# Step offsets of the score pipeline in the rounds of the sums, and the point where its hidden-activation tiles are allocated

A Trainium2 kernel in Tile, reviewed for correctness before it was run.

## The reference

~~~python
import numpy as np
import jax
import jax.numpy as jnp
def _softmax(x, axis=-1):
    return jax.nn.softmax(x, axis=axis)
def _gelu(x):
    return jax.nn.gelu(x, approximate=True)
def _silu(x):
    return jax.nn.silu(x)
def _sigmoid(x):
    return jax.nn.sigmoid(x)
def _layernorm(x, axis=-1, eps=1e-05):
    m = jnp.mean(x, axis=axis, keepdims=True)
    v = jnp.var(x, axis=axis, keepdims=True)
    return (x - m) / jnp.sqrt(v + eps)
def _scatter_add(tgt, idx, src, axis=0):
    return tgt.at[idx].add(src)
def _segment_sum(src, seg, n):
    return jax.ops.segment_sum(src, seg, n)
kernel_name = 'mk_gnn_resnorm_d1_gnn_r8_8e77fd'
def setup_inputs(seed: int=0):
    np.random.seed(seed)
    _w = jnp.asarray
    def _rec_inputs():
        import jax
        import jax.numpy as jnp
        _gk = jax.random.key(seed)
        x = -0.000202 + 1 * jax.random.normal(jax.random.fold_in(_gk, 1), (12500, 128), jnp.float32)
        _s = jax.random.randint(jax.random.fold_in(_gk, 2), (200000,), 0, 12500, jnp.int32)
        _d = jax.random.randint(jax.random.fold_in(_gk, 3), (200000,), 0, 12500, jnp.int32)
        _loop = jnp.arange(12500, dtype=jnp.int32)
        src = jnp.concatenate([_s, _d, _loop])
        dst = jnp.concatenate([_d, _s, _loop])
        _o = jnp.argsort(dst, stable=True)
        src = src[_o]
        dst = dst[_o]
        edge_attr_64 = -5.3897e-05 + 0.999841 * jax.random.normal(jax.random.fold_in(_gk, 11), (412500, 64), jnp.float32)
        return (x, src, dst, edge_attr_64)
    x, src, dst, edge_attr_64 = _rec_inputs()
    def _L0_gnn_setup():
        import jax, jax.numpy as jnp
        import numpy as np
        N, E, D, DE, H = (6250, 50000, 128, 64, 8)
        EPS = 1e-05
        SLOPE = 0.2
        key = jax.random.key(seed)
        ks = jax.random.split(key, 16)
        def lin(k, fan_in, fan_out):
            return (jax.random.normal(k, (fan_in, fan_out), jnp.float32) / np.sqrt(fan_in)).astype(jnp.float32)
        return {'node_features': jax.random.normal(ks[0], (N, D), jnp.float32), 'edge_features': jax.random.normal(ks[1], (E, DE), jnp.float32), 'Wn': lin(ks[2], D, D), 'bn': jnp.zeros((D,), jnp.float32), 'Wq': lin(ks[3], D, D), 'bq': jnp.zeros((D,), jnp.float32), 'Wk': lin(ks[4], D, D), 'bk': jnp.zeros((D,), jnp.float32), 'Wv': lin(ks[5], D, D), 'bv': jnp.zeros((D,), jnp.float32), 'We': lin(ks[6], DE, D), 'be': jnp.zeros((D,), jnp.float32), 'A1': lin(ks[7], 3 * D, D), 'b1': jnp.zeros((D,), jnp.float32), 'A2': lin(ks[8], D, H), 'b2': jnp.zeros((H,), jnp.float32), 'gamma': jnp.ones((D,), jnp.float32), 'beta': jnp.zeros((D,), jnp.float32), 'edge_index': jax.random.randint(ks[9], (2, E), 0, N, dtype=jnp.int32)}
    _L0_gnn_all = _L0_gnn_setup()
    _L0_gnn_in = {k: v for k, v in _L0_gnn_all.items() if k in ('Wn', 'bn', 'Wq', 'bq', 'Wk', 'bk', 'Wv', 'bv', 'We', 'be', 'A1', 'b1', 'A2', 'b2', 'gamma', 'beta')}
    del _L0_gnn_all
    return {'x': x, 'src': src, 'dst': dst, 'edge_attr_64': edge_attr_64, 'L0_gnn_Wn': _L0_gnn_in['Wn'], 'L0_gnn_bn': _L0_gnn_in['bn'], 'L0_gnn_Wq': _L0_gnn_in['Wq'], 'L0_gnn_bq': _L0_gnn_in['bq'], 'L0_gnn_Wk': _L0_gnn_in['Wk'], 'L0_gnn_bk': _L0_gnn_in['bk'], 'L0_gnn_Wv': _L0_gnn_in['Wv'], 'L0_gnn_bv': _L0_gnn_in['bv'], 'L0_gnn_We': _L0_gnn_in['We'], 'L0_gnn_be': _L0_gnn_in['be'], 'L0_gnn_A1': _L0_gnn_in['A1'], 'L0_gnn_b1': _L0_gnn_in['b1'], 'L0_gnn_A2': _L0_gnn_in['A2'], 'L0_gnn_b2': _L0_gnn_in['b2'], 'L0_gnn_gamma': _L0_gnn_in['gamma'], 'L0_gnn_beta': _L0_gnn_in['beta']}
def reference(x, src, dst, edge_attr_64, L0_gnn_Wn, L0_gnn_bn, L0_gnn_Wq, L0_gnn_bq, L0_gnn_Wk, L0_gnn_bk, L0_gnn_Wv, L0_gnn_bv, L0_gnn_We, L0_gnn_be, L0_gnn_A1, L0_gnn_b1, L0_gnn_A2, L0_gnn_b2, L0_gnn_gamma, L0_gnn_beta):
    import jax
    import jax.numpy as jnp
    def _L0_gnn_ref(node_features, edge_features, Wn, bn, Wq, bq, Wk, bk, Wv, bv, We, be, A1, b1, A2, b2, gamma, beta, edge_index):
        import jax, jax.numpy as jnp
        import numpy as np
        N, E, D, DE, H = (6250, 50000, 128, 64, 8)
        EPS = 1e-05
        SLOPE = 0.2
        num_nodes = node_features.shape[0]
        h = node_features @ Wn + bn
        q = node_features @ Wq + bq
        k = node_features @ Wk + bk
        v = node_features @ Wv + bv
        eh = edge_features @ We + be
        src, tgt = (edge_index[0], edge_index[1])
        attn_in = jnp.concatenate([q[src], k[tgt], eh], axis=-1)
        hmid = jax.nn.leaky_relu(attn_in @ A1 + b1, SLOPE)
        scores = jax.nn.leaky_relu(hmid @ A2 + b2, SLOPE)
        w = jax.nn.softmax(scores.mean(axis=-1), axis=0)
        out = jax.ops.segment_sum(w[:, None] * v[tgt], src, num_segments=num_nodes)
        y = h + out
        mu = y.mean(axis=-1, keepdims=True)
        var = y.var(axis=-1, keepdims=True)
        return gamma * (y - mu) / jnp.sqrt(var + EPS) + beta
    edge_index = jnp.stack([src, dst])
    x = _layernorm(x + _L0_gnn_ref(x, edge_attr_64, L0_gnn_Wn, L0_gnn_bn, L0_gnn_Wq, L0_gnn_bq, L0_gnn_Wk, L0_gnn_bk, L0_gnn_Wv, L0_gnn_bv, L0_gnn_We, L0_gnn_be, L0_gnn_A1, L0_gnn_b1, L0_gnn_A2, L0_gnn_b2, L0_gnn_gamma, L0_gnn_beta, edge_index), axis=-1)
    return x
_drawn_inputs = setup_inputs
def setup_inputs(seed=0):
    import zlib
    import numpy as np
    out = dict(_drawn_inputs(seed))
    spreads = {'L0_gnn_bn': (0.0, 0.1),
     'L0_gnn_bq': (0.0, 0.8),
     'L0_gnn_bk': (0.0, 0.8),
     'L0_gnn_bv': (0.0, 2.0),
     'L0_gnn_be': (0.0, 0.8),
     'L0_gnn_b1': (0.0, 0.8),
     'L0_gnn_b2': (0.0, 0.8),
     'L0_gnn_gamma': (1.0, 0.2),
     'L0_gnn_beta': (0.0, 0.1)}
    factors = {'edge_attr_64': 55.476,
     'L0_gnn_Wq': 64.0,
     'L0_gnn_Wk': 58.138,
     'L0_gnn_Wv': 64.0,
     'L0_gnn_We': 56.515,
     'L0_gnn_A1': 55.839,
     'L0_gnn_A2': 53.817}
    for name, (base, spread) in spreads.items():
        noise = np.random.default_rng([zlib.crc32(name.encode()), seed]).standard_normal(out[name].shape)
        drawn = base * np.exp(spread * noise) if base else spread * noise
        out[name] = jnp.asarray(drawn.astype(out[name].dtype))
    for name, factor in factors.items():
        out[name] = (out[name] * factor).astype(out[name].dtype)
    return out
~~~

## The kernel before

This version passed the check below.

Parts that the change does not touch are left out, as marked.

~~~python
from contextlib import ExitStack
import numpy as np
import concourse.bass as bass
import concourse.tile as tile
from concourse import bass_isa, mybir
from concourse._compat import with_exitstack
from concourse.masks import make_identity
FP = mybir.dt.float32
BF = mybir.dt.bfloat16
I32 = mybir.dt.int32
U8 = mybir.dt.uint8
HF = mybir.dt.float16
AF = mybir.ActivationFunctionType
ALU = mybir.AluOpType
AX = mybir.AxisListType
PSUM = bass.MemoryType.PSUM
DRAM = bass.MemoryType.DRAM
P = 128
D = 128
DE = 64
H = 8
EPS = 1e-5
SLOPE = 0.2
NB = 7
GT = 8
CG = 4
BLKS = 6
MORE = 2
XA = 3
SPAN = 42
PARTS = (60, 113, 153, 165), (225, 250), (297, 323), (363,), (403,)
NP = len(PARTS)
TABLE = (0, 1, 0, 0, 0)
ABOVE = (0, 0, 0, 7, 11)
NR = sum(map(len, PARTS))
PACE = 12
TABS = 2
WIDTH = 16
BLK = 4
HOLD = 7
LATE = 3
EARLY = 5
R = 4
WR = 260
CH = 104
class Plan:
    def __init__(self, n, e, nb, groups):
# ... lines 48 to 59 left out
        ]
        most = max(t + above for t, above in zip(self.tiles, ABOVE))
        assert TABLE[:TABS] == (0, 1) and not any(ABOVE[:TABS])
        assert all(t + a <= self.tiles[k] for t, a, k in zip(self.tiles, ABOVE, TABLE))
# ... lines 64 to 107 left out
):
# ... lines 109 to 111 left out
    T = src.shape[1]
    G = T // GT
    HALF = GT * P // 2
    const = ctx.enter_context(tc.tile_pool(name="gconst", bufs=1))
    dram = ctx.enter_context(tc.tile_pool(name="gdram", bufs=1, space=DRAM))
    tq = dram.tile([rows, D], FP, name="tq")
    tk = dram.tile([rows, D], FP, name="tk")
    tv = dram.tile([rows, D], FP, name="tv")
    acc = [dram.tile([rows + P, D], FP, name=f"acc{r}") for r in range(R)]
    srcI = const.tile([P, T], I32)
    nc.sync.dma_start(out=srcI, in_=src)
    nc.vector.tensor_scalar(srcI, srcI, rows - 1, None, op0=ALU.min)
    dstI = const.tile([P, T], I32)
    nc.sync.dma_start(out=dstI, in_=dst)
    ident = const.tile([P, P], FP)
    make_identity(nc, ident)
    below = const.tile([P, P], FP)
# ... lines 129 to 133 left out
    spare = const.tile([P, 1], FP)
    nc.gpsimd.iota(spare, pattern=[[0, 1]], base=rows, channel_multiplier=1,
                   allow_small_or_imprecise_dtypes=True)
    eps = const.tile([P, 1], FP)
    nc.vector.memset(eps, EPS)
    def row_bcast(ap, n, name):
        t = const.tile([P, n], FP, name=name)
# ... lines 141 to 145 left out
    A2s = const.tile([D, H], FP)
    nc.scalar.dma_start(out=A2s, in_=A2)
    We2 = const.tile([P, 2, D], FP)
    with tc.tile_pool(name="gprep", bufs=1) as prep, tc.tile_pool(
        name="gnodes", bufs=3
    ) as nodes, tc.tile_pool(name="gpprep", bufs=1, space=PSUM) as pprep, tc.tile_pool(
        name="gpnode", bufs=4, space=PSUM
    ) as pnode:
        zero = prep.tile([P, (nb + 1) * D], FP)
# ... lines 155 to 167 left out
        for g in range(nb // NB):
            xt = nodes.tile([D, NB, P], FP)
            nc.sync.dma_start(out=xt, in_=xT[:, g * NB : (g + 1) * NB, :])
            ns = nodes.tile([P, 4, NB, D], FP)
            for j in range(NB):
                pn = pnode.tile([P, 4 * D], FP)
# ... lines 174 to 184 left out
    srcF = const.tile([P, T], FP)
    nc.vector.tensor_copy(srcF, srcI)
    toSpare = const.tile([P, T], FP)
# ... lines 188 to 193 left out
    S = const.tile([P, T], FP)
    with tc.tile_pool(name="gea", bufs=3) as eap, tc.tile_pool(
        name="ggath", bufs=3
    ) as gp, tc.tile_pool(name="ghid", bufs=4) as hp, tc.tile_pool(
        name="gph", bufs=5, space=PSUM
    ) as php, tc.tile_pool(name="gpsc", bufs=2, space=PSUM) as pscp:
        for c0 in range(0, G, CG):
            ng = min(CG, G - c0)
            nt = ng * GT
            eat = eap.tile([P, CG, HALF], FP)
            nc.sync.dma_start(out=eat[:, :ng, :], in_=ea[:, c0 : c0 + ng, :])
            psc = pscp.tile([P, CG * GT, H], FP)
            for gi in range(ng):
                t0 = (c0 + gi) * GT
                qg = gp.tile([P, GT, D], FP)
                kg = gp.tile([P, GT, D], FP)
# ... lines 210 to 212 left out
                for h in range(2):
                    ph = php.tile([D, HALF], FP)
# ... lines 215 to 221 left out
                    low = hp.tile([D, HALF], FP)
                    nc.scalar.activation(low, ph, AF.Copy, scale=SLOPE)
                    hm = hp.tile([D, HALF], FP)
                    nc.vector.tensor_tensor(hm, ph, low, op=ALU.max)
                    for i in range(GT // 2):
                        nc.tensor.matmul(
                            psc[:, gi * GT + h * (GT // 2) + i, :],
                            hm[:, i * P : (i + 1) * P], A2s, start=True, stop=True,
                        )
            z = hp.tile([P, CG * GT, H], FP)
# ... lines 232 to 235 left out
            zl = hp.tile([P, CG * GT, H], FP)
# ... lines 237 to 248 left out
    mx = const.tile([P, 1], FP)
    nc.vector.tensor_reduce(mx, S, AX.X, ALU.max)
    mxa = const.tile([P, 1], FP)
    nc.gpsimd.partition_all_reduce(mxa, mx, P, bass_isa.ReduceOp.max)
    nmx = const.tile([P, 1], FP)
    nc.vector.tensor_scalar(nmx, mxa, -1.0 / H, None, op0=ALU.mult)
    sm = const.tile([P, 1], FP)
    nc.scalar.activation(S, S, AF.Exp, bias=nmx, scale=1.0 / H, accum_out=sm)
    sma = const.tile([P, 1], FP)
    nc.gpsimd.partition_all_reduce(sma, sm, P, bass_isa.ReduceOp.add)
    rs = const.tile([P, 1], FP)
    nc.vector.reciprocal(rs, sma)
    nc.vector.tensor_scalar(S, S, rs, None, op0=ALU.mult)
    with tc.tile_pool(name="gvg", bufs=3) as vp, tc.tile_pool(
        name="gsel", bufs=2 * GT + 2
    ) as sp, tc.tile_pool(name="gscr", bufs=2) as scrp, tc.tile_pool(
        name="gidx", bufs=3
    ) as ip, tc.tile_pool(name="gso", bufs=3) as op_, tc.tile_pool(
        name="gpT", bufs=4, space=PSUM
    ) as pTp, tc.tile_pool(name="gpo", bufs=4, space=PSUM) as pop:
        def front(g):
            vg = vp.tile([P, GT, D], FP)
            for i in range(GT):
                gather(vg[:, i, :], tv, dstI, g * GT + i)
            cnt = ip.tile([P, GT], FP)
            sels = []
            for q in range(GT // 4):
                pT = pTp.tile([P, 4, P], FP)
# ... lines 277 to 281 left out
                for i in range(4):
                    j = q * 4 + i
                    t = g * GT + j
                    sel = sp.tile([P, P], FP)
# ... lines 286 to 289 left out
                    scr = scrp.tile([P, P], FP)
# ... lines 291 to 296 left out
            mv = ip.tile([P, GT], FP)
# ... lines 298 to 300 left out
            idx = ip.tile([P, GT], I32)
            nc.vector.tensor_tensor(idx, mv, srcF[:, cols], op=ALU.add)
            return vg, sels, idx
        def back(g, vg, sels, idx):
            so = op_.tile([P, GT, D], FP)
            for q in range(GT // 4):
                po = pop.tile([P, 4, D], FP)
# ... lines 308 to 325 left out
    with tc.tile_pool(name="gfin", bufs=2) as fp, tc.tile_pool(name="gst", bufs=4) as stp:
        for g in range(nb // NB):
            bl = slice(g * NB, (g + 1) * NB)
            xs = fp.tile([P, NB, D], FP)
            nc.scalar.dma_start(out=xs, in_=x[:, bl, :])
            parts = fp.tile([P, R, NB, D], FP)
# ... lines 332 to 336 left out
            y = fp.tile([P, NB, D], FP)
            nc.vector.tensor_add(y, parts[:, 0, :, :], parts[:, 1, :, :])
            y2 = fp.tile([P, NB, D], FP)
# ... lines 340 to 342 left out
def first_layer(nc, prep, pprep, WqT, WkT, WeT, Wv, Wn, A1, bq, bk, be, bv, bn, b1, small=None):
    small = small or nc.sync
    A1s = prep.tile([D, 3, D], FP)
    nc.sync.dma_start(out=A1s, in_=A1.rearrange("(s k) d -> k s d", k=D))
    cols = prep.tile([D, 3], FP)
    for i, b in enumerate((bq, bk, be)):
        small.dma_start(out=cols[:, i : i + 1], in_=b)
    wT = prep.tile([D, 2, D], FP)
    nc.sync.dma_start(out=wT[:, 1, :], in_=WkT)
    nc.sync.dma_start(out=wT[:, 0, :], in_=WqT)
    b1_b = prep.tile([P, D], FP)
    small.dma_start(out=b1_b, in_=b1.to_broadcast([P, D]))
    bias = prep.tile([P, 4, D], FP)
# ... lines 356 to 358 left out
    W = prep.tile([D, 4, D], FP)
    nc.sync.dma_start(out=W[:, 2, :], in_=Wv)
    weT2 = prep.tile([D, 2, DE], FP)
# ... lines 362 to 364 left out
    pw = pprep.tile([P, 2, D], FP)
# ... lines 366 to 368 left out
    pe = pprep.tile([P, D], FP)
# ... lines 370 to 372 left out
    WeS = prep.tile([P, D], FP)
    nc.vector.tensor_copy(WeS, pe)
    pb = pprep.tile([P, D], FP)
# ... lines 376 to 382 left out
def two_norms(nc, fp, stp, y, xs, gamma_b, beta_b, eps, out, norms=None):
    def stats(y):
        mv = stp.tile([P, NB, 2], FP)
        for j in range(NB):
            st = stp.tile([P, 6], FP)
            nc.vector.bn_stats(st, y[:, j, :])
            nc.vector.bn_aggr(mv[:, j, :], st)
        sd = stp.tile([P, NB], FP)
        nc.scalar.activation(sd, mv[:, :, 1], AF.Sqrt, bias=eps)
        rstd = stp.tile([P, NB], FP)
        nc.vector.reciprocal(rstd, sd)
        return mv, rstd
    def normed(to, y, mv, rstd):
        if norms is not None:
            off = stp.tile([P, NB], FP)
# ... lines 398 to 413 left out
    n1 = fp.tile([P, NB, D], FP)
# ... lines 415 to 418 left out
    o = fp.tile([P, NB, D], FP)
# ... lines 420 to 424 left out
):
    nc = tc.nc
    nb = plan.nb
    T = src.shape[1]
    G = T // GT
    NBK = nb + 1
    EG = GT * P
    const = ctx.enter_context(tc.tile_pool(name="const", bufs=1))
    dram = ctx.enter_context(tc.tile_pool(name="dram", bufs=1, space=DRAM))
    qtab = dram.tile([P, nb, 2 * D], HF, name="qtab")
    kvtab = dram.tile([nb * P, 6 * D], BF, name="kvtab")
    htab = dram.tile([P, nb, D], FP, name="htab")
    xtab = dram.tile([P, nb, D], FP, name="xtab")
    atab = [dram.tile([P, nb, D], FP, name=f"atab{r}") for r in range(NR)]
    rtab = [dram.tile([plan.rows, WR], FP, name=f"rtab{k}") for k in range(TABS)]
    dtab = dram.tile([G, EG], U8, name="dtab")
    stab = dram.tile([G, 1], I32, name="stab")
    ident = const.tile([P, P], FP)
    make_identity(nc, ident)
    identB = const.tile([P, P], BF)
    nc.vector.tensor_copy(identB, ident)
    iotaE = const.tile([P, P, 4], BF)
    nc.gpsimd.iota(iotaE, pattern=[[1, P], [0, 4]], base=0, channel_multiplier=0,
                   allow_small_or_imprecise_dtypes=True)
    iotaP = const.tile([P, 1], FP)
    nc.gpsimd.iota(iotaP, pattern=[[0, 1]], base=0, channel_multiplier=1,
                   allow_small_or_imprecise_dtypes=True)
    eps = const.tile([P, 1], FP)
    nc.vector.memset(eps, EPS)
    fmax = max(plan.tiles[k] - plan.cap // P + max(plan.fill[k]) for k in range(TABS))
    zeros = dram.tile([P, fmax, WR], FP, name="zeros")
    empty = None
    def empties(pool):
        nonlocal empty
        empty = pool.tile([P, fmax, WR], FP, name="empty")
# ... lines 460 to 484 left out
    WeS = const.tile([P, D], FP)
    TM = max(min(BLK, WIDTH // t) * t for *_, t in plan.rounds)
    work = ctx.enter_context(ExitStack())
    pool = lambda name, bufs, **k: work.enter_context(tc.tile_pool(name=name, bufs=bufs, **k))
    hp = pool("hid", 5)
    Wqh, bias_qh, Wkv, bias_kv = (
        wts[:, 2 * D * i : 2 * D * (i + 1)].rearrange("k (s d) -> k s d", s=2)
        for wts in [hp.tile([D, 4 * P], FP, name="hm") for _ in range(2)] for i in range(2)
    )
    ng = nb // NB
    def kv_stages(pool, name, xt, j, m, sp, minus):
        own = {}
        def product():
            own["p"] = pool.tile([P, 4 * P], FP, name=name)
# ... lines 499 to 527 left out
    power = const.tile([P, nb], FP)
    bad = const.tile([P, 4 + 2 * NR], FP)
    nc.vector.memset(bad, -1.0)
    blk = const.tile([P, T], U8)
    srcl = const.tile([P, T], U8)
    twin = const.tile([P, T], U8)
    start = const.tile([1, G], I32)
    chunks = [(g, min(g + CH // 2, G)) for g in range(0, G, CH // 2)]
    mm = const.tile([P, 2, len(chunks)], FP)
    nc.vector.memset(mm, 0.0)
    def edges(tmp, c, size):
        g0, g1 = chunks[c]
        m = g1 - g0
        dI = tmp.tile([size, EG], I32, name="dI")
        nc.sync.dma_start(out=dI[:m, :], in_=dst_g[g0:g1, :])
        ts = slice(g0 * GT, g1 * GT)
        sI = tmp.tile([P, size * GT], I32, name="sI")
        nc.sync.dma_start(out=sI[:, : m * GT], in_=src[:, ts])
        yield
        first = tmp.tile([size, 1], FP, name="first")
# ... lines 548 to 551 left out
        db = tmp.tile([size, EG], U8, name="db")
        nc.vector.tensor_scalar(db[:m, :], dI[:m, :], first[:m, :], None, op0=ALU.subtract)
        nc.sync.dma_start(out=dtab[g0:g1, :], in_=db[:m, :])
        dl = tmp.tile([size, EG], BF, name="dl")
        nc.vector.tensor_scalar(dl[:m, :], dI[:m, :], first[:m, :], None, op0=ALU.subtract)
        row = tmp.tile([size, 1], I32, name="row")
# ... lines 558 to 565 left out
        q = tmp.tile([P, size * GT], FP, name="q")
# ... lines 567 to 574 left out
        pad = tmp.tile([P, size * GT], FP, name="pad")
# ... lines 576 to 580 left out
        bf = tmp.tile([P, size * GT], BF, name="bf")[:, : m * GT]
# ... lines 582 to 584 left out
        tw = tmp.tile([P, size * GT], BF, name="tw")
        nc.vector.memset(tw, 0.0)
        tg = tw[:, : m * GT].rearrange("p (g t) -> p g t", t=GT)
        for d in range(1, GT):
            if d % 2:
                yield
            same = tmp.tile([P, size, GT], BF, name="same")
# ... lines 592 to 596 left out
    with tc.tile_pool(name="tmp", bufs=1) as tmp, tc.tile_pool(
        name="prep", bufs=1
    ) as prep, tc.tile_pool(name="pprep", bufs=1, space=PSUM) as pprep, tc.tile_pool(
        name="pnode", bufs=4, space=PSUM
    ) as pnode:
        ids_of = edges(tmp, 0, CH // 2)
        next(ids_of)
        xt = prep.tile([D, NB, P], FP, name="xt")
# ... lines 605 to 611 left out
        minus = prep.tile([P, P], BF, name="minus")
        nc.vector.tensor_scalar(minus, ident, -1.0, None, op0=ALU.mult)
        skv = prep.tile([P, NB, 3, 2, D], BF, name="skv")
# ... lines 615 to 628 left out
    A2s = const.tile([D, 32], FP)
# ... lines 630 to 638 left out
    b2_r = const.tile([1, 32], FP)
# ... lines 640 to 648 left out
    b2_d = dram.tile([32, 1], FP, name="b2_d")
    nc.scalar.dma_start(out=b2_d.rearrange("h o -> o h"), in_=b2_r)
    b2_c = const.tile([P, 1], FP)
    headsum = const.tile([P, 4], FP)
    nc.vector.memset(headsum, 0.0)
    signs = const.tile([32, 1], FP)
# ... lines 655 to 662 left out
    def spans():
        lim = const.tile([P, 2], FP)
# ... lines 665 to 670 left out
    node = const.tile([P, 1], FP)
# ... lines 672 to 674 left out
    spare = const.tile([P, 1], FP)
# ... lines 676 to 679 left out
    above = const.tile([P, P], BF)
    nc.gpsimd.memset(above, 1.0)
    nc.gpsimd.affine_select(
        out=above, in_=above, compare_op=ALU.is_gt, fill=0.0, base=0,
        pattern=[[1, P]], channel_multiplier=-1,
    )
    rest = const.tile([P, P], BF)
    nc.vector.tensor_scalar(rest, above, -1.0, 1.0, op0=ALU.mult, op1=ALU.add)
    making = ctx.enter_context(ExitStack())
    def far(name, bufs, **k):
        return making.enter_context(tc.tile_pool(name=name, bufs=bufs, side="right", **k))
# ... lines 691 to 723 left out
    for t in sorted({plan.rounds[r][3] for r in last_rounds}):
        placed[t] = const.tile([P, t], FP, name=f"placed{t}")
        nc.gpsimd.iota(placed[t], pattern=[[1, t]], base=-t * P, channel_multiplier=t,
                       allow_small_or_imprecise_dtypes=True)
    def begin(p):
        pcs[p] = pcp.tile([P, 4 * P], FP, name="pc")[:, :NBK]
# ... lines 730 to 733 left out
    def make(p):
# ... lines 735 to 737 left out
        def load(g):
            if g >= G:
                return
            if g % 2 == 0:
                m = min(2, G - g)
                eat = eap.tile([P, 2, EG // 2], FP)
# ... lines 744 to 751 left out
            kvs = kvp.tile([P, 2 * D], BF)
# ... lines 753 to 757 left out
        def load_ids(g):
# ... lines 759 to 761 left out
            dstb = dsp.tile([P, 2, EG], U8)
# ... lines 763 to 770 left out
        def onehots(g):
            if g >= G:
                return
            if g % 4 == 0 or not near:
                near[:] = [g // 4 * 4, lp.tile([P, 4 * GT], BF, name="near")]
                some = blk[:, near[0] * GT : min(near[0] + 4, G) * GT]
                nc.vector.tensor_copy(near[1][:, : some.shape[1]], some)
            oh = lp.tile([P, 2, NBK, 4], BF)
# ... lines 779 to 786 left out
            few[g] = lp.tile([P, NBK], BF, name="few")
# ... lines 788 to 792 left out
            wide = wp.tile([P, 3, 3 * P + 2], BF, name="ohd")
# ... lines 794 to 807 left out
        def before(g):
# ... lines 809 to 815 left out
            if p == 0 and g == plan.gate:
                gated()
            count(g, above)
        def masked(g):
            if g >= G:
                return
            ats[g] = one.tile([P, GT, NBK], FP, name="ats")
# ... lines 823 to 828 left out
        def places(g):
            if g >= G:
                return
            pos = lp.tile([P, GT], FP)
            nc.vector.tensor_reduce(pos, ats.pop(g), AX.X, ALU.add)
            idx = ixp.tile([P, GT], I32)
# ... lines 835 to 843 left out
        def rows(g, j):
            (eat, kvs), ohd = data[g], ohds[g]
            if j and g < plan.rounds[0][1] - 1:
                pk = [
                    psmp.tile([P, 4 * P], FP, name="psm").rearrange("p (i w) -> p i w", i=2)
                    for h in range(2)
                ]
            else:
                both = pkvp.tile([P, 2, 2, 2 * D], FP, name="pkv")
# ... lines 853 to 867 left out
        def evacuate(g, j, pk):
            rec = rp.tile([P, 2, 2, WR], FP)
# ... lines 870 to 909 left out
        def limits(g):
# ... lines 911 to 917 left out
            lims[p] = [one.tile([P, NBK], FP, name=name) for name in names]
# ... lines 919 to 929 left out
        def ended(r):
# ... lines 931 to 935 left out
            masks[r] = maskp.tile([P, nb * max(placed)], U8, name="mask")
# ... lines 937 to 942 left out
        if p == 0:
            firsts.append(const.tile([NP, NBK], FP, name="firsts"))
            nc.sync.dma_start(out=firsts[0], in_=bounds[:NP, :])
            for g in range(4):
                load_ids(g)
                load(g)
            onehots(0)
            begin(0)
            before(0)
            masked(0)
            places(0)
        for g in range(g0, g1):
            yield
            load_ids(g + 3)
            limits(g + 4)
            pk = rows(g, 0)
            after(g)
            onehots(g + 1)
            yield
            evacuate(g, 0, pk)
            yield
            before(g + 1)
            yield
            pk = rows(g, 2)
            masked(g + 1)
            load(g + 4)
            yield
            evacuate(g, 2, pk)
            idxs.pop(g)
            places(g + 1)
            data.pop(g)
            ohds.pop(g)
            yield
        if p == NP - 1:
            ended(gates[g1])
    units = []
    for p, (*_, t) in enumerate(plan.rounds):
        wide = max(1, min(BLK, WIDTH // t))
        units += [
            (p, list(range(b, min(b + wide, nb))), t) for b in range(0, nb, wide)
        ]
    NU = len(units)
    ref = const.tile([P, NU + 1], FP)
    nc.vector.memset(ref, 3e38)
    sums = const.tile([P, NU], FP)
    nc.vector.memset(sums, 0.0)
    refs = const.tile([P, nb], FP)
    last = [NU]
    turns = [0, 0]
    state = {}
    def spare_buffer(i):
        j = i - (NU - sum(p == NR - 1 for p, _, _ in units))
        return int(j >= 0 and j % (BLKS + MORE) % (BLKS // MORE + 1) == BLKS // MORE)
    def lags(p, nk):
        L, e = 2 * nk, 1
        turn = 11 if nk > 3 else 12
        if p == NR - 1:
            return last_lags(nk)
        f = L + 4 + 3 * e
        return dict(
            every=max(7, L), per=2, lead=turn + 8 - (nk < 4), sources=-turn - 2 - e, turn=-turn,
            turned=-turn + 1 + e, spread=-turn + 3 + 2 * e, q=-7, onehot=-1 - e, sloped=1,
            leaky=2, scores=L + 1, above=L + 2 + e, heads=L + 3 + 2 * e, maxima=f, maximum=f + 1,
            reference=f + 2 + e, weights=f + 3 + e, old=f + 7, lowered=f + 6 + e,
            select=f + 1 + e, weigh=f + 3 + e, add=f + 5 + e, total=f + 4 + e + L,
            store=f + 7 + e + L,
        )
    def last_lags(nk):
        L, e = max(6, 3 * nk // 2), int(nk > 3)
        turn, f = 12 + e, L + 6 + e
        return dict(
            every=L, lead=22 + 3 * e, per=L / nk, sources=-turn - 3, turn=-turn, turned=-turn + 2,
            spread=-turn + 6, q=-7, onehot=-2, sloped=1, leaky=2, scores=L + 1,
            above=L + 3 + e, heads=L + 5 + e, maxima=f, maximum=f + 1, reference=f + 2,
            weights=f + 3, old=f, lowered=f + 6, select=f + 1, weigh=f + 3, add=f + 5,
            total=f + 4 + L, store=f + 7 + L,
        )
    def sums_of(bp):
        plans, s0, first, free, done, starts, ends = [], 19, None, ([], []), [], {}, {}
        for p, bs, t in units:
            nt = len(bs) * t
            nk = -(-nt // 4)
            o = lags(p, max(nk, 3))
            if plans:
                s0 += plans[-1][4]["every"]
            mine = free[spare_buffer(len(plans))]
            held = MORE if mine is free[1] else BLKS
            load_at = mine[-held] + 1 if len(mine) >= held else 0
            lead = o["lead"] if p in starts or p == 0 else o["lead"] + LATE
            s0 = max(s0, load_at + lead - 1)
            if first is not None:
                s0 = max(s0, first - o["maxima"])
            if len(done) > 1:
                s0 = max(s0, done[-2] + 1 - o["heads"])
            while p < NR - 1 and any(
                a[2] + a[4]["scores"] <= s0 + o["turn"] < a[2] + a[4]["above"] for a in plans[-4:]
            ):
                s0 += 1
            load_at = max(load_at, s0 - lead)
            mine.append(s0 + o["total"] - 1)
            done.append(s0 + o["total"])
            first = s0 + o["maxima"] + o["per"] * nk
            starts.setdefault(p, load_at)
            ends[p] = load_at
            plans.append((nt, nk, s0, load_at, o))
        steps = {}
        def do(step, fn, *args, late=0):
            steps.setdefault(max(int(step // 1), 0), []).append((late + step % 1, fn, args))
        def load(i):
            r, bs, t = units[i]
            cap, n, m = plan.cap, plans[i][0], len(bs)
            p, _, t0, _ = plan.rounds[r]
            t0 += ABOVE[p]
            rt = (late["blk"] if spare_buffer(i) else bp).tile([P, TM, WR], FP, name="rt")
            rows_in = nc.sync.dma_start(
                out=rt[:, :n, :].rearrange("p (u t) w -> p u (t w)", u=m),
                in_=rtab[TABLE[p]][bs[0] * cap : (bs[0] + m) * cap, :]
                .rearrange("(u c) w -> u c w", u=m)[:, t0 * P : (t0 + t) * P, :]
                .rearrange("u (p t) w -> p u (t w)", p=P),
            ).ins
            of_part = [k for k, q in enumerate(plan.rounds) if q[0] == p]
            for k in range(of_part.index(r) + 1, len(of_part)):
                tc.declare_no_dep(rows_in, group=f"rows{p}.{k}", reason="tiles that are full")
            for q in range(NP):
                for k in range(len(PARTS[q]) if plan.apart(p, q) else 0):
                    tc.declare_no_dep(rows_in, group=f"rows{q}.{k}", reason="other tiles")
            tc.add_to_no_dep_group(f"loads{p}.{of_part.index(r)}", rows_in)
            if r == of_part[-1]:
                for one in tail_of[p][-GT:]:
                    tc.add_manual_dep(
                        rows_in, one.name, mybir.DependencyInfo(
                            mybir.DependencyClass.Sync, mybir.DependencyReason.DATA
                        ), reason="records of the part",
                    )
            state[i] = dict(rt=rt, hm={}, oh={}, sel={})
        def load_q(i):
            bs = units[i][1]
            qs = qp.tile([P, BLK, 2, D], HF, name="qs")
# ... lines 1081 to 1083 left out
            )
            state[i]["qs"] = qs
        def sources(i):
            st, nt = state[i], plans[i][0]
            st["sl"] = slp.tile([P, TM], BF, name="sl")
            p, bs, t = units[i]
# ... lines 1090 to 1092 left out
            nc.vector.scalar_tensor_tensor(
                st["sl"][:, :nt], masks[p][:, bs[0] * t : (bs[-1] + 1) * t], -1e30,
                st["rt"][:, :nt, 2 * D], op0=ALU.mult, op1=ALU.add,
            )
        def turn(i):
            st, nt = state[i], plans[i][0]
            st["pT"] = late.get("turn", pscp).tile([P, 4 * P], FP, name="psc")
            nc.tensor.matmul(
                st["pT"][:nt, :P], st["sl"][:, :nt], identB, start=True, stop=True
            )
        def turned(i):
            st, nt = state[i], plans[i][0]
            st["slT"] = scp.tile([TM, P], U8, name="slT")
            nc.scalar.activation(st["slT"][:nt, :], st.pop("pT")[:nt, :P], AF.Relu)
        def put(i):
            st, nt = state[i], plans[i][0]
            st["row"] = srow.tile([TM, P], U8, name="row")
            nc.scalar.dma_start(out=st["row"][:nt, :], in_=st.pop("slT")[:nt, :])
        def spread(i):
            st, nt = state[i], plans[i][0]
            st["rowB"] = rowp.tile([P, TM * P], U8, name="rowB")
            nc.scalar.dma_start(
                out=st["rowB"][:, : nt * P],
                in_=st.pop("row")[:nt, :].rearrange("t e -> (t e)")[None, :]
                .to_broadcast([P, nt * P]),
            )
        def onehot(i, t0, n, k):
            st = state[i]
            st["oh"][k] = op_.tile([P, 4 * P], BF, name="ohT")
            _, bs, t = units[i]
            for u in range(t0 // t, (t0 + n - 1) // t + 1):
                a, b = max(t0, u * t), min(t0 + n, (u + 1) * t)
                nc.vector.tensor_scalar(
                    st["oh"][k][:, (a - t0) * P : (b - t0) * P], st["rowB"][:, a * P : b * P],
                    iotaP, power[:, bs[u] : bs[u] + 1], op0=ALU.is_equal, op1=ALU.mult,
                )
        def hidden(i, t0, c, n, k):
            st = state[i]
            oh = st["oh"].pop(k)
            turns[0] += 1
            ph = (late["ph"] if late and turns[0] % 4 > 1 else php).tile(
                [D, 4 * P], FP, name="ph"
            )
            for j in range(n):
                nc.tensor.matmul(
                    ph[:, j * P : (j + 1) * P], st["rt"][:, t0 + j, :D], ident,
                    is_transpose=True, start=(j == 0), stop=False,
                )
            t, j0 = units[i][2], t0
            while j0 < t0 + n:
                j1 = min(t0 + n, (j0 // t + 1) * t)
                cols = slice((j0 - t0) * P, (j1 - t0) * P)
                for s in range(2):
                    nc.tensor.matmul(
                        ph[:, cols], st["qs"][:, j0 // t, s, :], oh[:, cols], start=False,
                        stop=(s == 1 and j1 == t0 + n),
                    )
                j0 = j1
            st["hm"][k] = hp.tile([D, 4 * P], FP, name="hm")
            st["ph", k] = ph
        def sloped(i, t0, c, n, k):
            hm = state[i]["hm"][k][:, : n * P]
            nc.scalar.activation(hm, state[i]["ph", k][:, : n * P], AF.Copy, scale=SLOPE)
        def leaky(i, t0, c, n, k):
            hm, ph = state[i]["hm"][k][:, : n * P], state[i].pop(("ph", k))
            nc.vector.tensor_tensor(hm, ph[:, : n * P], hm, op=ALU.max)
        def slices(m):
            return min(4, m), [(j, min(4, m - j)) for j in range(0, m, 4)]
        def scores(i, t0, m):
            st = state[i]
            sw, sl = slices(m)
            psc = pscp.tile([P, 4 * P], FP, name="psc")
            for q, (j, n) in enumerate(sl):
                nc.tensor.matmul(
                    psc[32 * q : 32 * q + 32, : n * P], A2s, st["hm"].pop(q)[:, : n * P],
                    start=True, stop=True,
                )
            full = sum(n == sw for _, n in sl)
            st["z"] = psc, [(0, 32 * full, sw)] + [
                (32 * q, 32 * q + 32, n) for q, (_, n) in enumerate(sl) if q >= full
            ]
        def above_zero(i):
            st = state[i]
            psc, pieces = st["z"]
            st["z"] = z = zp_.tile([P, 4 * P], FP, name="z")
            for p0, p1, n in pieces:
                nc.scalar.activation(
                    z[p0:p1, : n * P], psc[p0:p1, : n * P], AF.Relu, bias=b2_c[p0:p1, :]
                )
        def heads(i, t0, m):
            st = state[i]
            sw, sl = slices(m)
            if t0 == 0:
                st["psS"] = psmp.tile([P, 4 * P], FP, name="psm")
            z = st.pop("z")
            for j in range(sw):
                nv = sum(n > j for _, n in sl)
                nc.tensor.matmul(
                    st["psS"][:, t0 + j : t0 + j + (nv - 1) * sw + 1 : sw],
                    z[: 32 * nv, j * P : (j + 1) * P], headsum[: 32 * nv, :nv],
                    start=True, stop=True,
                )
        def maxima(i):
            st, nt = state[i], plans[i][0]
            st["S"] = scp.tile([P, TM], FP, name="S")
            nc.vector.scalar_tensor_tensor(
                st["S"][:, :nt], st["sl"][:, :nt], 0.0, st["psS"][:, :nt],
                op0=ALU.min, op1=ALU.add,
            )
            st["mx"] = scp.tile([P, 1], FP, name="mx")
            nc.vector.tensor_reduce(st["mx"], st["S"][:, :nt], AX.X, ALU.max)
        def maximum(i):
            st = state[i]
            psS = st["psS"]
            nc.tensor.matmul(
                psS[:, :P], st.pop("mx").to_broadcast([P, P]), ident, is_transpose=True,
                start=True, stop=True
            )
        def reference(i):
            st, u = state[i], i
            psS = st["psS"]
            m1 = scp.tile([P, 1], FP, name="m1")
# ... lines 1215 to 1220 left out
        def weights(i):
            st, nt, u = state[i], plans[i][0], i
            st["w"] = scp.tile([P, TM], FP, name="w")
            nc.scalar.activation(
# ... lines 1225 to 1227 left out
        def select(i, t0, n):
            st = state[i]
            ohs = selp.tile([P, P, 4], BF, name="ohs")
            nc.vector.tensor_tensor(
# ... lines 1232 to 1237 left out
        def weigh(i, t0, n):
            st = state[i]
            ohs = st["sel"].pop(t0)
            ohw = selp.tile([P, 4, P], FP, name="ohw")
# ... lines 1242 to 1246 left out
        def before_it(i):
            p, bs, _ = units[i]
            if p:
# ... lines 1250 to 1253 left out
                old = pool.tile([P, BLK, D], FP, name="old")
                nc.sync.dma_start(out=old[:, : len(bs), :], in_=atab[p - 1][:, bs[0] : bs[-1] + 1, :])
                state[i]["old"] = old
        def lowered(i):
            p, bs, _ = units[i]
            here, m = refs[:, bs[0] : bs[-1] + 1], len(bs)
            if p:
                state[i]["by"] = scp.tile([P, BLK], FP, name="by")
                nc.scalar.activation(
                    state[i]["by"][:, :m], here, AF.Exp, bias=ref[:, i : i + 1], scale=-1.0
                )
            nc.scalar.activation(here, ref[:, i : i + 1].to_broadcast([P, m]), AF.Copy)
        def add(i, t0, n):
            st, t = state[i], units[i][2]
            ohw = st["sel"].pop(t0)
            for j in range(n):
# ... lines 1270 to 1274 left out
        def total(i):
            st, (p, bs, _) = state[i], units[i]
            m, psS = len(bs), st.pop("psS")
            if p == 0:
                st["old"] = oldp.tile([P, BLK, D], FP, name="old")
# ... lines 1280 to 1295 left out
        def store(i):
            p, bs, _ = units[i]
            nc.sync.dma_start(
                out=atab[p][:, bs[0] : bs[-1] + 1, :], in_=state.pop(i)["old"][:, : len(bs), :]
            )
        def pieces(i):
            at = list(range(0, plans[i][0], 4)) + [plans[i][0]]
            return list(zip(at[:-1], at[1:]))
        shut = max(starts[NR - 1] - HOLD, ends[NR - 2] + 1)
        for i, (nt, nk, s0, load_at, o) in enumerate(plans):
            do(load_at, load, i)
            do(s0 + o["sources"], sources, i)
            do(s0 + o["turn"], turn, i)
            do(s0 + o["turned"], turned, i)
            do(s0 + o["turned"], put, i)
            do(s0 + o["spread"], spread, i)
            do(s0 + o["q"], load_q, i)
            for k, (c, c1) in enumerate(pieces(i)):
                n, s = c1 - c, s0 + o["per"] * k
                do(s + o["onehot"], onehot, i, c, n, k)
                do(s, hidden, i, c, c, n, k)
                do(s + o["sloped"], sloped, i, c, c, n, k, late=1)
                do(s + o["leaky"], leaky, i, c, c, n, k, late=1)
            do(s0 + o["scores"], scores, i, 0, nt)
            do(s0 + o["above"], above_zero, i)
            do(s0 + o["heads"], heads, i, 0, nt)
            do(s0 + o["maxima"], maxima, i)
            do(s0 + o["maximum"], maximum, i, late=1)
            do(s0 + o["reference"], reference, i)
            do(s0 + o["weights"], weights, i)
# ... lines 1326 to 1330 left out
            for j, t0 in enumerate(range(0, nt, 4)):
                n = min(4, nt - t0)
                do(s0 + o["select"] + o["per"] * j, select, i, t0, n)
                do(s0 + o["weigh"] + o["per"] * j, weigh, i, t0, n)
                do(s0 + o["add"] + o["per"] * j, add, i, t0, n)
            do(s0 + o["total"], total, i)
            do(s0 + o["store"], store, i)
# ... lines 1338 to 1343 left out
    def closing(bp, do, s0, s1, s2):
# ... lines 1345 to 1349 left out
        def rows_x(g):
            gb["x", g] = t = late["end"].tile([P, 2, 2, WR], FP, name="rec")
# ... lines 1352 to 1360 left out
        def load_gamma():
            gb["gamma"] = late["gamma"].tile([P, D], FP, name="gamma")
# ... lines 1363 to 1368 left out
        def factors():
            fac, zz = (hp.tile([P, 4 * P], FP, name="hm") for i in range(2))
# ... lines 1371 to 1376 left out
        def whole():
            gb["zp"] = scp.tile([P, 1], FP, name="zp")
            nc.vector.tensor_mul(gb["zz"], sums, gb["fac"])
            nc.vector.tensor_reduce(gb["zp"], gb["zz"], AX.X, ALU.add)
        def spread_z():
            gb["pm"] = pscp.tile([P, 4 * P], FP, name="psc")
            nc.tensor.matmul(gb["pm"][:, 1:2], gb["ones"], gb["zp"], start=True, stop=True)
        def over_z():
            gb["rs"] = scp.tile([P, 1], FP, name="rs")
# ... lines 1386 to 1390 left out
        def checked(k):
            if k == 0:
                gb["bd"] = scp.tile([P, 1], FP, name="bd")
# ... lines 1394 to 1398 left out
            else:
                b1x = scp.tile([1, 1], FP, name="b1x")
# ... lines 1401 to 1411 left out
        def fetch(st):
            bl = st["bl"]
            rt = bp.tile([P, TM, WR], FP, name="rt").rearrange("p t w -> p (t w)")
# ... lines 1415 to 1418 left out
        def tile_y(st):
            pool = late["ph"] if st["bl"].start // NB % 2 else php
            parts = [pool.tile([P, 4 * P], FP, name="ph") for _ in range(2)]
            st["y", 1] = [parts[j // 4][:, j % 4 * D : (j % 4 + 1) * D] for j in range(NB)]
        def diagonals(st):
            t = late["end"].tile([P, 2, 2, WR], FP, name="rec").rearrange("p a b w -> p (a b w)")
# ... lines 1425 to 1441 left out
        def added(st):
            odd = st["bl"].start // NB % 2
            pool, name = (psmp, "psm") if odd else (pscp, "psc")
            part, m = pool.tile([P, 4 * P], FP, name=name), 4
# ... lines 1446 to 1456 left out
        def stats(t):
            sm = scp.tile([P, 2, 10 * NB], FP, name="sm")
# ... lines 1459 to 1462 left out
            for k, st in both(t)[1]:
                st["rstd", k], st["off", k] = gb["rstd"][:, k - 1, :], gb["off"][:, k - 1, :]
                for j in range(NB):
                    nc.vector.bn_stats(gb["s6"][:, k - 1, j, :], st["y", k][j])
        def spread(t):
            w = both(t)[0]
            s6, total, dif, rstd = (gb[k][:, w] for k in ("s6", "sum", "dif", "rstd"))
# ... lines 1470 to 1499 left out
        for t in range(-2, ng + 3):
# ... lines 1501 to 1505 left out
            if 0 <= t < ng + 2:
                do(s, stats, t)
                do(s, spread, t)
            at(s, t + 2, diagonals)
            at(s, t - 1, gained)
# ... lines 1511 to 1516 left out
    xp, np_, tmp = (
        tab_pool.enter_context(tc.tile_pool(name=name, bufs=bufs))
# ... lines 1519 to 1521 left out
    def powers(g, q):
        most = power[:, g * NB : (g + 1) * NB]
        less = np_.tile([P, NB], FP, name="least")
# ... lines 1525 to 1533 left out
        inv = np_.tile([P, NB], FP, name="inverse")
# ... lines 1535 to 1543 left out
    def parts3(to, rest, half):
        most = len(to) - 1
        for s in range(most + 1):
            nc.scalar.activation(to[s], rest, AF.Copy)
            yield
            if s < most:
                less = np_.tile([P, NB, 2, D], FP, name=f"less{s}")
# ... lines 1551 to 1554 left out
    def tables():
        jobs = [(True, c) for c in range(1, ng)] + [(False, g) for g in range(ng)]
        xts = {}
        def load_x(i):
            if i < len(jobs):
                kv, g = jobs[i]
                xts[i] = xp.tile([D, NB, P], FP, name="xt")
# ... lines 1562 to 1564 left out
        minus = np_.tile([P, P], BF, name="minus")
        nc.vector.tensor_scalar(minus, ident, -1.0, None, op0=ALU.mult)
        load_x(0)
        yield
        flying, per = {}, -(-NB // 2)
        for s in range(3 * per * (ng - 1) + 5):
            k, odd = divmod(s, 3)
            i, j = divmod(k, per)
            if not odd and i < ng - 1:
                if j == 0:
                    load_x(i + 1)
                    sp = np_.tile([P, NB, 3, 2, D], BF, name=f"sp{i % 2}")
# ... lines 1577 to 1579 left out
            for k in sorted(flying):
                of, stages = flying[k]
                stages[s - 3 * k]()
                if s - 3 * k == len(stages) - 1:
                    flying.pop(k)
                    i, j = divmod(k, per)
                    if j == per - 1:
                        xts.pop(i)
                        nc.sync.dma_start(
# ... lines 1589 to 1592 left out
        for i, (kv, g) in enumerate(jobs):
# ... lines 1594 to 1597 left out
            ns = np_.tile([P, NB, 2, D], FP, name=f"ns{i % 2}")
            for j in range(NB + 1):
                before = ph if j else None
                if j < NB:
                    ph = php.tile([P, 4 * P], FP, name="ph")
# ... lines 1603 to 1612 left out
            sq = np_.tile([P, NB, 2, 1, D], HF, name="sq")
# ... lines 1614 to 1623 left out
    def covered():
        most = np_.tile([1, G], FP, name="most")
# ... lines 1626 to 1639 left out
    with tc.manual_schedule():
# ... lines 1641 to 1690 left out
        for name, of, bufs, k in (
            ("blk", "blk2", MORE, {}), ("end", "end", 4, {}), ("gamma", "gam", 1, {}),
            ("old", "old2", 3, {}), ("ph", "ph2", 2, dict(space=PSUM)),
            ("turn", "trn", 1, dict(space=PSUM)),
        ):
            late[name] = far(of, bufs, **k)
# ... lines 1697 to 1699 left out
def kernel_body(tc, n, n_edges, x, xT, src, dst, dst_g, bounds, xN, *rest):
    nc = tc.nc
    plan = Plan(n, n_edges, x.shape[1], src.shape[1] // GT)
    with tc.tile_pool(name="flag", bufs=1) as fpool:
        flag = fpool.tile([1, 1], I32)
# ... lines 1705 to 1710 left out
def kernel(**inputs):
# ... lines 1712 to 1749 left out
    for name, v in ins.items():
        v = np.ascontiguousarray(v)
        arrays[f"in_{name}"] = v
        args.append(
            nc.dram_tensor(
# ... lines 1755 to 1757 left out
    out = nc.dram_tensor("out_0", (P, nb, d), FP, kind="ExternalOutput").ap()
# ... lines 1759 to 1763 left out
~~~

## The change

The change retimes the software pipeline that turns edge records into attention scores. `sources` runs one step later in the ordinary rounds, so its inputs have longer to arrive. The `scores` matmuls run one step later, so they no longer press on the last `leaky`. The `hm` tile is now requested in `sloped`, where it is first written, and five `hid` buffers still cover the longer wait until `scores`.

~~~diff
--- before.py
+++ after.py
@@ -999,11 +999,11 @@
         if p == NR - 1:
             return last_lags(nk)
         f = L + 4 + 3 * e
         return dict(
-            every=max(7, L), per=2, lead=turn + 8 - (nk < 4), sources=-turn - 2 - e, turn=-turn,
+            every=max(7, L), per=2, lead=turn + 8 - (nk < 4), sources=-turn - 2, turn=-turn,
             turned=-turn + 1 + e, spread=-turn + 3 + 2 * e, q=-7, onehot=-1 - e, sloped=1,
-            leaky=2, scores=L + 1, above=L + 2 + e, heads=L + 3 + 2 * e, maxima=f, maximum=f + 1,
+            leaky=2, scores=L + 1 + e, above=L + 2 + e, heads=L + 3 + 2 * e, maxima=f, maximum=f + 1,
             reference=f + 2 + e, weights=f + 3 + e, old=f + 7, lowered=f + 6 + e,
             select=f + 1 + e, weigh=f + 3 + e, add=f + 5 + e, total=f + 4 + e + L,
             store=f + 7 + e + L,
         )
@@ -1011,9 +1011,9 @@
         L, e = max(6, 3 * nk // 2), int(nk > 3)
         turn, f = 12 + e, L + 6 + e
         return dict(
             every=L, lead=22 + 3 * e, per=L / nk, sources=-turn - 3, turn=-turn, turned=-turn + 2,
-            spread=-turn + 6, q=-7, onehot=-2, sloped=1, leaky=2, scores=L + 1,
+            spread=-turn + 6, q=-7, onehot=-2, sloped=1, leaky=2, scores=L + 1 + e,
             above=L + 3 + e, heads=L + 5 + e, maxima=f, maximum=f + 1, reference=f + 2,
             weights=f + 3, old=f, lowered=f + 6, select=f + 1, weigh=f + 3, add=f + 5,
             total=f + 4 + L, store=f + 7 + L,
         )
@@ -1147,11 +1147,11 @@
                         ph[:, cols], st["qs"][:, j0 // t, s, :], oh[:, cols], start=False,
                         stop=(s == 1 and j1 == t0 + n),
                     )
                 j0 = j1
-            st["hm"][k] = hp.tile([D, 4 * P], FP, name="hm")
             st["ph", k] = ph
         def sloped(i, t0, c, n, k):
+            state[i]["hm"][k] = hp.tile([D, 4 * P], FP, name="hm")
             hm = state[i]["hm"][k][:, : n * P]
             nc.scalar.activation(hm, state[i]["ph", k][:, : n * P], AF.Copy, scale=SLOPE)
         def leaky(i, t0, c, n, k):
             hm, ph = state[i]["hm"][k][:, : n * P], state[i].pop(("ph", k))
~~~

## The check

The check is the build for the chip, then a run in the instruction-level simulator with its race detector on. The run must end, and the outputs must be finite and agree with the reference within bounds. The ways it can end:

A. it passes
B. a data race: two accesses to the same memory (SBUF, PSUM or DRAM) that nothing orders, a PSUM bank conflict among them
C. a semaphore race: a wait that different increments can meet, or an increment or clear that is not ordered with a wait and can change what the wait sees
D. deadlock or hang: instructions wait on each other for ever, whether the build finds the cycle, the simulator stops, or the run times out
E. NaN or inf turns up in an output or on the way
F. wrong values: finite, but they differ from the reference by more than the check allows
G. a read of memory that was never written or still holds another tile's data, or an access out of bounds
H. the build refuses the kernel: no space, an operand or instruction that the hardware rules do not allow, or a check of the builder such as low-precision accumulation
I. the chip stops the program with an error

## The review, before the run

**Single `psc` bank, shared by `turn` and `scores` (highest risk).** The pool declarations are not shown, so the banks are counted from use.
- `pkv` is `[P, 2, 2, 2 * D]` fp32, which is two banks, and `pc` is one. Together they equal the three banks that `late["ph"]` (2) and `late["turn"]` (1) take over later.
- `rows` holds two `psm` tiles at once, and `tile_y` takes two `ph` tiles from one pool.
- That leaves 8 - 3 - 2 - 2 = 1 bank for `pscp`. Until the last round, `late.get("turn", pscp)` puts `pT` in that same bank.

The order is fixed by `tc.manual_schedule()`. The Trainium skill's PSUM page says the ScalarE queue is strict FIFO and that matmuls run in program order. Call the `turn` step of a later unit T and the `scores` step of an earlier unit S.
- The guard is `a[2] + a[4]["scores"] <= s0 + o["turn"] < a[2] + a[4]["above"]`.
- Before the change, S = L+1 and `above` = S+2, so T in {S, S+1} was refused. The case T = S-1 was harmless: `turned` at T+2 = S+1 came before `above` at S+2.
- After the change, S = L+2 and `above` = S+1, so only T = S is refused. T = S-1 now puts `turned` at S+1, the same step as `above`.
- Both are queued with `late=0`, and the earlier unit is appended first. If the hidden dispatcher sorts stably, ScalarE meets `above_zero` first.
- The cycle is then: `above_zero(a)` waits for `scores(a)`, which waits for the bank held by `pT(b)`. That bank is freed by `turned(b)`, which stands behind `above_zero(a)` in ScalarE's queue.

**Does T = S-1 occur?** `plan.rounds` is hidden, but the group counts suggest its sizes.
- `PARTS` and `ABOVE` = (…, 7, 11) fit about 15, 8, 7, 4, 4 tiles per part and rounds of t = 4,4,3,4,4,4,3,4,4,4.
- Rounds with t = 3 have nk = 3, L = 6 and `every` = 7. Their last unit, at q, has two blocks and also uses L = 6.
- The next round has nk = 4. Its first unit r is set by the load: `mine[-6]+1` = q-35+24, and lead is 19+LATE = 22, so r = q-11+21 = q+10.
- The following unit has s0 = r+8 = q+18, and none of its other bounds is larger. So T = q+18-11 = q+7.
- For the unit at q, `scores` is q+8 and `above` is q+9. T = S-1, so the new guard lets it through. `turned` is at q+9, beside `above`.
- The old guard covered [q+7, q+9) and moved this unit by two steps.

This happens at both t = 3 to t = 4 boundaries, before `late["turn"]` exists. Steady runs are clean: for nk = 4, T lies 5 or 13 after `s0` of the earlier unit, against S = 10. For nk = 3 it lies 2 or 9, against S = 8 and `above` = 9.

**`hm`, five buffers.** For nk = 4 in an ordinary round, four tiles live until s0+10. The next unit adds one at s0+9, and its second comes at s0+11. In the last round `scores` is at step 8 with key 0, and the second `sloped` of the next unit is at step 8 with key 1.5. Five is exactly enough, and `st["hm"][k]` is set before `leaky` and `scores` read it.

**`sl`.** `sources` still runs two steps before `turn`, and the tile dependency orders VectorE before TensorE. Safe.

**`psm`.** The offsets of `heads` and `total` are unchanged, and the `done[-2]` rule still keeps two units apart. Safe.

**`rt` and the DRAM tables.** Load steps and the declared dependencies keep their form. No new race is visible.

**Numerics, shapes, uninitialised reads.** No operand, dtype or accumulation flag changes, and the `hm` slices are the same.

The place that deserves the least trust is the one-step gap between `scores` and `above` in `lags`, with `turned` two steps after `turn`.

Chances: A 21, B 1, C 1, D 71, E 1, F 1, G 1, H 3, I 0.
Forecast: D

## The result

The version deadlocked.

~~~text
DeadlockException: Deadlock detected!
Tile psc_26160 (needed by I-26161, InstMatmult from kernel.py::1166) is waiting for a slot of tag 'psc' (without tag= or offset=, a tile's tag is its name) of pool 'psc' (bufs=1); all of that tag's slots are held by psc_26133.
If the tiles on a line above must be live at the same time, raise bufs= for their tag or give some of them another tag.
  line 1759, in kernel: with tile.TileContext(nc) as tc:
~~~

## The repair

A later version passed the same check. Against the failing version:

~~~diff
--- before.py
+++ after.py
@@ -1029,19 +1029,21 @@
             held = MORE if mine is free[1] else BLKS
             load_at = mine[-held] + 1 if len(mine) >= held else 0
             lead = o["lead"] if p in starts or p == 0 else o["lead"] + LATE
             s0 = max(s0, load_at + lead - 1)
             if first is not None:
                 s0 = max(s0, first - o["maxima"])
             if len(done) > 1:
                 s0 = max(s0, done[-2] + 1 - o["heads"])
             while p < NR - 1 and any(
-                a[2] + a[4]["scores"] <= s0 + o["turn"] < a[2] + a[4]["above"] for a in plans[-4:]
+                a[2] + a[4]["scores"] <= s0 + o["turn"] < a[2] + a[4]["above"]
+                or s0 + o["turn"] <= a[2] + a[4]["scores"] <= s0 + o["turned"]
+                for a in plans[-4:]
             ):
                 s0 += 1
             load_at = max(load_at, s0 - lead)
             mine.append(s0 + o["total"] - 1)
             done.append(s0 + o["total"])
             first = s0 + o["maxima"] + o["per"] * nk
             starts.setdefault(p, load_at)
             ends[p] = load_at
             plans.append((nt, nk, s0, load_at, o))
~~~

## Why

**The message.** The waiter is tile `psc_26160`, needed by a matmul at `kernel.py::1166`. Counting lines from the hunk header `+1147,11`, line 1166 is the matmul in `scores`. The pool has `bufs=1`, and `psc_26133`, a lower-numbered tile, holds its only slot.

**Who holds the slot.** In `sums_of`, two functions take a `psc` tile from `pscp`:
- `scores`, whose tile is freed by `above_zero`;
- `turn`, through `late.get("turn", pscp)` before the late pools exist, whose tile is freed by `turned`.

An earlier `scores` tile does not fit as the holder. Units are at least six steps apart, and `above` follows one or two steps after `scores`. The holder is therefore most likely a `pT` from `turn`.

**The arithmetic.** Let `a` be an earlier unit and `b` a later one. Steps are relative to the `s0` of `a`, with e = 1, and T is the step of `turn(b)`. The guard refuses T when `a[2] + a[4]["scores"] <= s0 + o["turn"] < a[2] + a[4]["above"]`.
- Before the change, `scores` was at L+1 and `above` at L+3. T = L+1 and T = L+2 were refused.
- After the change, `scores=L + 1 + e` is L+2 and `above` is still L+3. Only T = L+2 is refused.

T = L+1 is newly admitted. The code order is then:
1. `turn(b)` at L+1 takes the slot.
2. `scores(a)` at L+2 asks for it.
3. `above_zero(a)` and `turned(b)` both fall at L+3. `a` is scheduled first and neither carries `late`, so `above_zero(a)` comes first if the dispatcher keeps that order.

The holder `pT(b)` precedes the waiter, the tile of `scores(a)`. `scores(a)` waits for `turned(b)`. `turned(b)` stands behind `above_zero(a)` on ScalarE, which waits for `scores(a)`. The cycle is closed.

**The repair.** It adds `or s0 + o["turn"] <= a[2] + a[4]["scores"] <= s0 + o["turned"]`, which refuses any T with `scores(a)` at T, T+1 or T+2. The old clause stays. For T = L+1 both T = L+1 and T = L+2 are refused, so `s0` moves by two steps to T = L+3, as it would have before the change. `above_zero(a)` falls at L+3 as well, and it comes ahead of `turn(b)` if the dispatcher keeps the order in which they were scheduled.

This is a cure. The order of use of the single slot changes, no dependency is waived, and `bufs` stays at 1. The later version passed with it.

**What is not involved.** The `sources` offset, the `hm` tile moved into `sloped`, and the `scores` offset in `last_lags` are not touched by the repair and stay in the passing version. Units of the last round are outside the guard (`p < NR - 1`).

**Not settled.**
- Which units collide: the message names no round, and `plan.rounds` is left out.
- Whether the ScalarE order is needed, or whether the manual schedule would refuse `scores(a)` merely for preceding `turned(b)` in the code. Both accounts lead to the same lines.
- Whether the part of the new clause that refuses `scores(a)` at T+2 was needed.

## On a chip

The build stops, so nothing reaches the chip. If the same queues were issued with `above_zero` ahead of `turned`, the program would hang: the Trainium skill's PSUM page says that the ScalarE queue is strict FIFO, and its page on debugging hangs lists unsatisfiable waits as a cause. That rests on these pages and on the inferred ScalarE order, which no run shows.

## The review in hindsight

The forecast was right, and the message fits its cause: pool `psc` has one slot, the waiter is the matmul of `scores`, and the holder is an earlier tile. The deciding step was to recompute the guard's window after the edit: "only T = S is refused. T = S-1 now puts `turned` at S+1, the same step as `above`." The single bank was counted from the use of the other pools, and `bufs=1` confirms it.

Two points are weaker than they read. The pair of units at the t = 3 to t = 4 boundary rests on tile counts guessed from `PARTS` and `ABOVE`, and the message neither confirms nor refutes it. "The case T = S-1 was harmless" before the change was reasoned from steps. The passing run does not show it for the pair that was worked out, because there the old guard moved T to S+2.

The review also left S = T+2 unexamined, which the repair refuses as well.

## What to carry to other kernels

When a stage of a hand-scheduled pipeline moves, re-evaluate every guard written in terms of that stage's offset: a window between two offsets changes width when only one of them moves, and here it shrank. For a pool with one slot shared by two kinds of tile, check both directions: whether the new tile begins inside the old one's life, and whether the old one's first write falls inside the new one's life. Then check the queue of the engine that frees the slot, because a release behind an instruction that waits, directly or through another engine, for the same slot closes a cycle.
